# Pre-normalised graph layer with edge messages, row normalisation and residual output

A Trainium2 kernel in raw Bass, and a series of changes to it. Each change is traced through the code, then its result is given.

Each step handles one chunk of P * TD dense rows and one group of P * TE edges, and twelve steps make one unrolled loop body. The sync queue loads x rows, `same` and `srow` and stores results. Pool gathers source and destination rows of x several steps ahead into twelve slots of `xs` and `xd`, and scatters finished edge rows three steps behind. VectorE computes row statistics, the segment scan, degree counts and the residual outputs; ScalarE does Relu, Sqrt and Square passes and PSUM copies; TensorE does the transposes, the products with w1 and w2, and the degree lookup in `pe_x`. Hand-placed counting semaphores order all of it, with wait values computed from the step by `Step`.

## The inputs

The reference program's inputs, by name, type and shape:

~~~text
x: float32 [100000, 128]
src: int32 [25000]
dst: int32 [25000]
L0_gnn_W1: float32 [128, 128]
L0_gnn_W2: float32 [128, 128]
~~~

## The kernel

This version passes the check below. Parts that the changes do not touch are left out, as marked.

~~~python
from contextlib import ExitStack
import numpy as np
import concourse.bass as bass
from concourse import mybir
ALU = mybir.AluOpType
ACT = mybir.ActivationFunctionType
AX = mybir.AxisListType
F32 = mybir.dt.float32
F16 = mybir.dt.float16
BF16 = mybir.dt.bfloat16
I32 = mybir.dt.int32
P = 128
D = 128
EPS = 1e-5
NORM_MIN = 1e-12
SLOPE = 0.2
TD = 16
TE = 4
TS = TD + 2 * TE
NQ = TD // 4
BUFS = 4
XBUFS = 12
UN = 12
class Step:
    def __init__(self, blk, r):
        self.blk, self.r = blk, r
    def __call__(self, d=0):
        return self.blk * UN + (self.r + d)
    def buf(self, d=0, n=BUFS):
        return (self.r + d) % n
    def dma(self, d=0, per=1, n=BUFS):
        return (self.blk * (UN // n) + ((self.r + d) // n + 1)) * (16 * per)
def gnn_preln_kernel(nc, x, src, dst, W1, W2, out):
    N = x.shape[0]
    E = src.shape[0]
    CH = P * TD
    STEPS = -(-N // CH)
    G = STEPS * TE
    assert G * P >= E and D == x.shape[1]
    LASTP = (N - (STEPS - 1) * CH) // TD
    assert (STEPS - 1) * CH + LASTP * TD == N
    Q = G // 2
    QW = 2 * P
    QF = E // QW
    QR = E - QF * QW
    assert QF == Q - 1 and 0 < QR < QW
    RW = G
    RL = E - (P - 1) * RW
    assert 0 < RL <= RW and 2 * RW + TE <= 512
    BEYOND = 1 << 17
    assert N < BEYOND
    PAD = float(1 << 20)
    AHEAD = 5
    LOOPS = (STEPS - 1 - AHEAD) // UN
    srcd = nc.dram_tensor("src_rows", [Q, QW], F32).ap()
    nfd = nc.dram_tensor("same_segment", [Q, QW], BF16).ap()
    unsortd = nc.dram_tensor("unsorted_rows", [Q, 1], F32).ap()
    GP = G * P
    CW = 4 * P
    padded = nc.dram_tensor("padded_edges", [2, GP], I32).ap()
    sdst = nc.dram_tensor("sorted_dst", [GP + 2, 1], I32).ap()
    ssrc = nc.dram_tensor("sorted_src", [GP + 2, 1], I32).ap()
    flagd = nc.dram_tensor("late_flag", [1, 1], I32).ap()
    lated = nc.dram_tensor("edge_rows", [Q * P, 2 * D], F32).ap()
    with ExitStack() as ctx:
        def sb(name, shape, dt=F32):
            return ctx.enter_context(nc.sbuf_tensor(name, shape, dt))
        def sem(name):
            return ctx.enter_context(nc.semaphore(name))
        def sems(name, n=BUFS):
            return [sem(f"{name}{i}") for i in range(n)]
        ident = sb("ident", [P, P])
        nident = sb("nident", [P, P])
# ... lines 74 to 80 left out
        ct = sb("ct", [P, 2, 4 * D])
        xs = sb("xs", [P, XBUFS, TE, D])
        xd = sb("xd", [P, XBUFS, TE, D])
        srow = sb("srow", [P, BUFS, TE * P])
        ge = sb("ge", [P, 2, 2, TE * P], F16)
        first = sb("first", [P, 1])
        ftab = sb("ftab", [P, 2, RW], F16)
        fcar = sb("fcar", [P, 1], F16)
        fcarf = sb("fcarf", [P, 1])
        s4 = sb("s4", [P, Q, 2])
        cnt = sb("cnt", [P, TE])
        deg = sb("deg", [P, TE])
        same = sb("same", [P, BUFS, TE * P], BF16)
        hs = sb("hs", [P, 2, TE, D])
        hd = sb("hd", [P, 2, TE, D])
        hdt = sb("hdt", [P, 2, TE * P])
        agg = sb("agg", [P, 2, TE * P])
        prod = sb("prod", [P, 2, TE * P])
        msg = sb("msg", [P, 2, TE * D])
        ye = sb("ye", [P, BUFS, TE * D])
        oe = sb("oe", [P, BUFS, TE, D])
        bst = sb("bst", [P, 2, TS * 3])
        mean = bst[:, :, 1::3]
        m2 = bst[:, :, 2::3]
        guard = sb("guard", [P, BUFS, TD + TE])
        sd = sb("sd", [P, 2 * TE])
        rs = sb("rs", [P, 2, 2 * TE])
        scs = sb("scs", [P, 2, 2 * TE])
        bia = sb("bia", [P, 2, 2 * TE])
        ss = sb("ss", [P, BUFS, TD + TE])
        d2 = sb("d2", [P, TD + 3 * TE])
        dd = sb("dd", [P, TD + 3 * TE])
        rd = sb("rd", [P, TD + 3 * TE])
        junk = sb("junk", [P, TD + TE, D], BF16)
        cjk = sb("cjk", [P, TE, RW], BF16)
        idx = sb("idx", [P, STEPS, 3, 2, 2], I32)
        idl = sb("idl", [P, Q, 2], I32)
        nd = sb("nd", [P, Q, 2])
        stage = sb("stage", [P, XBUFS, 2 * TE], I32)
        sstage = sb("sstage", [P, BUFS, TE], I32)
        lstage = sb("lstage", [P, 2, 2], I32)
        nf16 = sb("nf16", [Q, QW], BF16)
        rowi = sb("rowi", [Q, 2], I32)
        lim = sb("lim", [Q, 1])
# ... lines 125 to 136 left out
        iotai = oe[:, 0, :, :].rearrange("p t f -> p (t f)")[:, 0:QW].bitcast(I32)
        fdp = xo[:, 1, 5 * QW:5 * QW + 2 * RW].bitcast(I32).rearrange("p (a w) -> p a w", a=2)
        fdd = xo[:, 1, 5 * QW + 2 * RW:5 * QW + 3 * RW].bitcast(I32)
        masks = xin[:, 0, :].rearrange("p (k w) -> p k w", k=4)
        crow, crowf, cjunk, cio = (xin[:, 1, k * CW:(k + 1) * CW] for k in range(4))
# ... lines 142 to 150 left out
        pt = ctx.enter_context(nc.psum_tensor("pt", [P, 2, 512], F32))
        pu = ctx.enter_context(nc.psum_tensor("pu", [P, 2, 512], F32))
        pe_s = ctx.enter_context(nc.psum_tensor("pe_s", [P, 512], F32))
        pe_d = ctx.enter_context(nc.psum_tensor("pe_d", [P, 512], F32))
        pe_m = ctx.enter_context(nc.psum_tensor("pe_m", [P, 512], F32))
        pe_x = ctx.enter_context(nc.psum_tensor("pe_x", [P, 512], F32))
# ... lines 157 to 198 left out
        x_loaded2 = sems("x_loaded2_")
        same_loaded = sems("same_loaded")
        xs_got = sems("xs_got", XBUFS)
        xd_got = sems("xd_got", XBUFS)
        srow_loaded = sems("srow_loaded")
        ge_done = sem("ge_done")
        lk_done = sem("lk_done")
        cnt_done = sem("cnt_done")
        dg_chain = sem("dg_chain")
        dg_done = sem("dg_done")
        out_stored = sems("out_stored")
        late_stored = sems("late_stored")
        scattered = sems("scattered")
        staged = sem("staged")
        sstaged = sem("sstaged")
        bn_done = sem("bn_done")
        sd_ready = sem("sd_ready")
        rs_chain = sem("rs_chain")
        affine_ready = sem("affine_ready")
        relu_done = sem("relu_done")
        et_done = sem("et_done")
        hdt_done = sem("hdt_done")
# ... lines 221 to 229 left out
        y_done = sem("y_done")
        ss_done = sem("ss_done")
        d2_ready = sem("d2_ready")
        dd_ready = sem("dd_ready")
        rd_ready = sem("rd_ready")
# ... lines 235 to 238 left out
        def steps(eng, do, last):
            for i in range(UN):
                do(Step(0, i), i)
            with eng.Fori(1, LOOPS) as blk:
                for r in range(UN):
                    do(Step(blk, r), None)
            for i in range(LOOPS * UN, last + 1):
                do(Step(LOOPS, i - LOOPS * UN), i)
        def has(i, d):
            return i is None or 0 <= i + d < STEPS
        def chunk(t, s, i, d):
            if i is not None and i + d == STEPS - 1:
                return t[(STEPS - 1) * CH:N, :].rearrange("(p t) f -> p (t f)", t=TD), LASTP
            return t[bass.ds(s(d) * CH, CH), :].rearrange("(p t) f -> p (t f)", t=TD), P
        block = ctx.enter_context(nc.Block())
        @block.sync
        def _(sp):
# ... lines 256 to 268 left out
            for a, at in ((0, 0), (1, 1)):
                for lo, hi in ((0, 112), (112, P - 1)):
                    sp.dma_start(fdp[at + lo:at + hi, a, :], flat(dst, lo * RW, hi * RW, hi - lo)).then_inc(s_fd, 16)
            sp.dma_start(fdp[P - 1:P, 0, 0:RL], flat(dst, (P - 1) * RW, E, 1)).then_inc(s_fd, 16)
            sp.wait_ge(s_unsorted, 1)
            sp.dma_start(unsortd, ucol[:]).then_inc(s_udram, 16)
# ... lines 275 to 284 left out
            def load_srow(s, d):
                sp.dma_start(
                    srow[:, s.buf(d), :],
                    src_flat[bass.ds(s(d) * (TE * P), TE * P)].rearrange("(o w) -> o w", o=1).to_broadcast([P, TE * P]),
                ).then_inc(srow_loaded[s.buf(d)], 16)
            for i in range(3):
                load_srow(Step(0, 0), i)
            def do(s, i):
                if has(i, 0):
                    if has(i, -4):
                        sp.wait_ge(f_done, s(-3))
                    src_rows, np_ = chunk(x, s, i, 0)
                    for half, loaded in enumerate((x_loaded, x_loaded2)):
                        f = slice(half * TD * D // 2, (half + 1) * TD * D // 2)
                        sp.dma_start(xin[0:np_, s.buf(), f], src_rows[:, f]).then_inc(loaded[s.buf()], 16)
                    sp.dma_start(
                        same[:, s.buf(), :],
                        same_flat[bass.ds(s() * (TE * P), TE * P)].rearrange("(o w) -> o w", o=1).to_broadcast([P, TE * P]),
                    ).then_inc(same_loaded[s.buf()], 16)
                if has(i, 3):
                    if has(i, -1):
                        sp.wait_ge(ge_done, s())
                    load_srow(s, 3)
                if has(i, -4):
                    sp.wait_ge(f_done, s(-3))
                    dst_rows, np_ = chunk(out, s, i, -4)
                    sp.dma_start(dst_rows, xo[0:np_, s.buf(-4, 2), :]).then_inc(out_stored[s.buf(-4)], 16)
                    sp.dma_start(lated[bass.ds(s(-4) * (2 * P), 2 * P), :].rearrange("(h p) w -> p h w", h=2),
                                 oe[:, s.buf(-4), :, :].rearrange("p (h t) f -> p h (t f)", h=2)
                                 ).then_inc(late_stored[s.buf(-4)], 16)
# ... lines 315 to 320 left out
        def _(pool):
# ... lines 322 to 329 left out
            with pool.If(unsorted > 0):
# ... lines 331 to 346 left out
                def load_chunk(c):
                    pool.dma_start(crowi, padded[0, bass.ds(c * CW, CW)].rearrange("(o w) -> o w", o=1)
                                   .to_broadcast([P, CW])).then_inc(u_row, 16)
# ... lines 350 to 355 left out
                def stage_group(g, b):
                    pool.tensor_copy(estage[:, b, :], ecol[:, bass.ds(g, 1), :].rearrange("p o c -> p (o c)")
                                     ).then_inc(u_staged, 1)
                def put_group(g, b, first=False, last=False):
                    if not first:
                        pool.wait_ge(u_put, g * 32)
                    pool.wait_ge(u_staged, g + 1)
                    if not last:
                        stage_group(g + 1, 1 - b)
                    for c, to in ((1, sdst), (2, ssrc)):
                        pool.indirect_dma_start(
                            out=to, out_offset=bass.IndirectOffsetOnAxis(ap=estage[:, b, 0:1], axis=0),
                            in_=estage[:, b, c:c + 1], in_offset=None, bounds_check=end_limit, oob_is_err=False,
                        ).then_inc(u_put, 16)
# ... lines 370 to 386 left out
            def gather(to, rows, index, limit, done):
                pool.indirect_dma_start(out=to, out_offset=None, in_=rows,
                                        in_offset=bass.IndirectOffsetOnAxis(ap=index, axis=0),
                                        bounds_check=limit, oob_is_err=False).then_inc(done, 16)
            def scatter(rows, index, done):
                pool.indirect_dma_start(out=out, out_offset=bass.IndirectOffsetOnAxis(ap=index, axis=0),
                                        in_=rows, in_offset=None,
                                        bounds_check=row_limit, oob_is_err=False).then_inc(done, 16)
            def stage_gather(s, d):
                pool.tensor_copy(stage[:, s.buf(d, XBUFS), :],
                                 idx[:, bass.ds(s(d), 1), 0:2, :, :].rearrange("p o a q h -> p (o a q h)")
                                 ).then_inc(staged, 1)
            def stage_scatter(s, d):
                pool.tensor_copy(sstage[:, s.buf(d), :],
                                 idx[:, bass.ds(s(d), 1), 2:3, :, :].rearrange("p o a q h -> p (o a q h)")
                                 ).then_inc(sstaged, 1)
            def gather_rows(s, i, d):
                b = s.buf(d, XBUFS)
                if has(i, d - XBUFS):
                    pool.wait_ge(relu_done, s(d - XBUFS + 1))
                    pool.wait_ge(f_done, s(d - XBUFS + 1))
                after = d - XBUFS + 1
                if has(i, after):
                    used = s.buf(after, XBUFS)
                    pool.wait_ge(xs_got[used], s.dma(after, TE, XBUFS))
                    pool.wait_ge(xd_got[used], s.dma(after, TE, XBUFS))
                pool.wait_ge(staged, s(d + 1))
                if has(i, d + 1):
                    stage_gather(s, d + 1)
                for k in range(TE):
                    gather(xs[:, b, k, :], x, stage[:, b, k:k + 1], row_limit, xs_got[b])
                for k in range(TE):
                    gather(xd[:, b, k, :], x, stage[:, b, TE + k:TE + k + 1], row_limit, xd_got[b])
            stage_gather(Step(0, 0), 0)
            stage_scatter(Step(0, 0), 0)
            for i in range(AHEAD):
                gather_rows(Step(0, i), i, 0)
            def do(s, i):
                if has(i, AHEAD):
                    gather_rows(s, i, AHEAD)
                if has(i, -3):
                    b = s.buf(-3)
                    pool.wait_ge(f_done, s(-2))
                    pool.wait_ge(out_stored[b], s.dma(-3))
                    if has(i, -4):
                        pool.wait_ge(out_stored[s.buf(-4)], s.dma(-4))
                    if has(i, -6):
                        pool.wait_ge(scattered[s.buf(-6)], s.dma(-6, TE))
                    pool.wait_ge(sstaged, s(-2))
                    if has(i, -2):
                        stage_scatter(s, -2)
                    for k in range(TE):
                        scatter(oe[:, b, k, :], sstage[:, b, k:k + 1], scattered[b])
            steps(pool, do, STEPS + 2)
            for b in range(BUFS):
                n = len(range(b, STEPS, BUFS))
                pool.wait_ge(scattered[b], 16 * TE * n)
                pool.wait_ge(out_stored[b], 16 * n)
# ... lines 445 to 447 left out
            with pool.If(late > 0):
                def bring(q, b):
                    pool.tensor_copy(lstage[:, b, :], idl[:, bass.ds(q, 1), :].rearrange("p o h -> p (o h)")
                                     ).then_inc(lstaged, 1)
                    pool.dma_start(lrow[:, b, :], lated[bass.ds(q * P, P), :]).then_inc(late_got[b], 16)
                def put(q, b, times, first=False, last=False):
                    pool.wait_ge(late_got[b], times * 16 + 16)
                    if not first:
                        pool.wait_ge(late_put, q * 32)
                    pool.wait_ge(lstaged, q + 1)
                    if not last:
                        bring(q + 1, 1 - b)
                    for h in range(2):
                        scatter(lrow[:, b, h * D:(h + 1) * D], lstage[:, b, h:h + 1], late_put)
# ... lines 462 to 470 left out
        def _(dve):
            link = [0]
            def chain(ins):
                link[0] += 1
                ins.then_inc(s_ch, 1)
                dve.wait_ge(s_ch, link[0])
# ... lines 477 to 491 left out
            dve.wait_ge(s_ident, 1)
            dve.tensor_scalar(nident[:], ident[:], -1.0, None, ALU.mult).then_inc(s_const, 1)
            dve.wait_ge(s_nat, 16 * 9)
            dve.scalar_tensor_tensor(flf, nat[:, 1, :], 0.0, nat[:, 0, :], ALU.add, ALU.is_gt, accum_out=ucol[:]
# ... lines 496 to 524 left out
            with dve.If(unsorted > 0):
                ulink = [0]
                def uchain(ins, after=0):
                    ulink[0] += 1
                    ins.then_inc(u_ch, 1)
                    dve.wait_ge(u_ch, ulink[0] + after)
# ... lines 531 to 544 left out
                with dve.Fori(0, GP // CW) as c:
# ... lines 546 to 548 left out
                    dve.wait_ge(u_used, c + 1)
                    dve.tensor_copy(thr[:, bass.ds(c * 4, 4)], dcf[:, bass.ds(c * 4, 4)]).then_inc(u_ch, 1)
                    with dve.Fori(0, G) as g:
                        dve.wait_ge(u_ch, c * each + g + (before + 1))
                        dve.tensor_scalar(cjunk, crowf, thr[:, bass.ds(g, 1)], None, ALU.is_lt, ALU.add,
                                          accum_out=cacc[:, bass.ds(g, 1)]).then_inc(u_ch, 1)
                    for k in range(4):
                        dve.wait_ge(u_ch, c * each + (before + 1 + G + k))
                        dve.scalar_tensor_tensor(cjunk, crowf, dcf[:, bass.ds(c * 4 + k, 1)], masks[:, k, :],
                                                 ALU.is_equal, ALU.mult, accum_out=tie[:, k:k + 1]).then_inc(u_ch, 1)
                    dve.wait_ge(u_ch, c * each + (before + 1 + G + 4))
                    dve.tensor_tensor(rank, rank, cacc, ALU.add).then_inc(u_ch, 1)
                    dve.wait_ge(u_ch, c * each + (before + 2 + G + 4))
                    dve.tensor_tensor(rank[:, bass.ds(c * 4, 4)], rank[:, bass.ds(c * 4, 4)], tie, ALU.add
                                      ).then_inc(u_ch, 1)
                dve.wait_ge(u_ch, GP // CW * each + before)
                dve.tensor_scalar(ecol[:, :, 0], rank, 1.0, None, ALU.add).then_inc(u_rank, 1)
                dve.wait_ge(u_rank, 1)
                dve.wait_ge(u_back, 96)
# ... lines 568 to 574 left out
            chain(dve.tensor_tensor_scan(rows[0:1, 3, 0:Q], rows[0:1, 1, 0:Q], rows[0:1, 0, 0:Q], 0.0,
                                         ALU.mult, ALU.add))
            dve.tensor_tensor(rows[0:1, 4, 1:Q], rows[0:1, 2, 1:Q], rows[0:1, 3, 0:Q - 1], ALU.mult).then_inc(s_carryrow, 1)
            dve.wait_ge(s_carry, 1)
            chain(dve.tensor_copy(flr[:], pe_d[0:Q, 0:1]))
# ... lines 580 to 583 left out
            dve.tensor_copy(endc[:, 5:6], cloc[:, 0:1])
            dve.tensor_scalar(endc[:, 6:7], cloc[:, 0:1], 0.0, None, ALU.is_equal).then_inc(s_firstc, 1)
            chain(dve.tensor_scalar(fsm, cloc, 0.0, None, ALU.is_equal))
            dve.wait_ge(s_firsts, 1)
            for k in range(2):
                last = dve.tensor_copy(rows[0:1, 6 + k, 0:Q], pe_s[0:1, k * P:k * P + Q])
            chain(last)
            dve.tensor_tensor_scan(rows[0:1, 8, Q - 1::-1], rows[0:1, 7, Q - 1::-1], rows[0:1, 6, Q - 1::-1], 0.0,
                                   ALU.mult, ALU.add).then_inc(s_totalrow, 1)
            dve.wait_ge(s_totals, 1)
            chain(dve.tensor_copy(flr[:], pe_d[0:Q, 0:1]))
            dve.scalar_tensor_tensor(natf[:, 7, :], fsm, flr[:, 0:1], cloc, ALU.mult, ALU.add
                                     ).then_inc(s_natf, 1)
            dve.wait_ge(s_turn, 1)
            for h in range(2):
                for a in range(5):
# ... lines 600 to 602 left out
                    elif a == 3:
                        dve.tensor_copy(idl[:, :, h], col)
                    else:
                        last = dve.tensor_copy(nd[:, :, h], col)
                dve.tensor_scalar(s4[:, :, h], turned[0][:, h * P:h * P + Q], 0.25, None, ALU.mult)
            last.then_inc(s_idx, 1)
            dve.wait_ge(s_fd, 16 * 5)
            chain(dve.tensor_scalar(fdp[:], fdp[:], BEYOND, None, ALU.min))
            chain(dve.tensor_copy(first[:], fdp[:, 0, 0:1]))
            chain(dve.memset(first[0:1, :], -1.0))
            dve.tensor_scalar(cjk[:, 0, :], fdp[:, 1, :], first[:, 0:1], None, ALU.is_equal, ALU.add, accum_out=fcarf[:])
            chain(dve.tensor_tensor(fdd, fdp[:, 0, :], fdp[:, 1, :], ALU.subtract))
            dve.tensor_copy(fcar[:], fcarf[:])
            dve.tensor_scalar(fdp[:, 0, :], fdd, 7, None, ALU.logical_shift_right)
            chain(dve.tensor_scalar(fdp[:, 1, :], fdd, 127, None, ALU.bitwise_and))
            dve.tensor_scalar(ftab[:, 0, :], fdp[:, 0, :], 32.0, None, ALU.mult)
            dve.tensor_scalar(ftab[:, 1, :], fdp[:, 1, :], 0.25, None, ALU.mult).then_inc(s_ftab, 1)
            ndf = nd[:].rearrange("p q h -> p (q h)")
            s4f = s4[:].rearrange("p q h -> p (q h)")
            def row_masks(s, d, i=None):
                h = s.buf(d, 2)
                dve.wait_ge(srow_loaded[s.buf(d)], s.dma(d))
                if i is None or i + d >= 2:
                    dve.wait_ge(lk_done, s(d - 1) * 2)
                dve.tensor_scalar(ge[:, h, 0, :], srow[:, s.buf(d), :], first[:, 0:1], None, ALU.is_ge)
                dve.tensor_scalar(ge[:, h, 1, :], srow[:, s.buf(d), :], first[:, 0:1], None, ALU.is_equal
                                  ).then_inc(ge_done, 1)
            def count_pair(s, d, half):
                dve.wait_ge(lk_done, s(d) * 2 + (half + 1))
                for k in range(2):
                    last = dve.tensor_scalar(cjk[:, half * 2 + k, :], pe_x[:, k * RW:(k + 1) * RW],
                                             s4f[:, bass.ds(s(d) * TE + (half * 2 + k), 1)], None,
                                             ALU.is_equal, ALU.add, accum_out=cnt[:, half * 2 + k:half * 2 + k + 1])
                last.then_inc(cnt_done, 1)
            def degrees(s, d):
                dve.wait_ge(cnt_done, s(d) * 2 + 2)
                dve.scalar_tensor_tensor(deg[:], cnt[:], 1.0, pe_x[:, 2 * RW:2 * RW + TE], ALU.max, ALU.add
                                         ).then_inc(dg_chain, 1)
                dve.wait_ge(dg_chain, s(d + 1))
                dve.tensor_tensor(d2[:, TD + TE:TD + 2 * TE], deg[:], ndf[:, bass.ds(s(d) * TE, TE)], ALU.mult
                                  ).then_inc(dg_done, 1)
            for d in range(2):
                row_masks(Step(0, 0), d, 0)
            for half in range(2):
                count_pair(Step(0, 0), 0, half)
            degrees(Step(0, 0), 0)
            row_masks(Step(0, 0), 2, 0)
            for half in range(2):
                count_pair(Step(0, 0), 1, half)
            dve.wait_ge(dd_ready, 1)
            dve.reciprocal(rd[:], dd[:]).then_inc(rd_ready, 1)
            degrees(Step(0, 0), 1)
            def row_pair(s, d, at, rows):
                return dve.bn_stats(bst[:, s.buf(d, 2), at * 3:(at + 2) * 3], rows)
            def stats_dense(s, d):
                b = s.buf(d)
                dve.wait_ge(x_loaded[b], s.dma(d))
                for t in range(0, TD, 2):
                    if t == TD // 2:
                        dve.wait_ge(x_loaded2[b], s.dma(d))
                    row_pair(s, d, t, xin[:, b, t * D:(t + 2) * D].rearrange("p (r f) -> p f r", r=2))
            def stats_edges(s, d):
                e = s.buf(d, XBUFS)
                dve.wait_ge(xs_got[e], s.dma(d, TE, XBUFS))
                for t in range(0, TE, 2):
                    row_pair(s, d, TD + t, xs[:, e, t:t + 2, :].rearrange("p r f -> p f r"))
                dve.wait_ge(xd_got[e], s.dma(d, TE, XBUFS))
                for t in range(0, TE, 2):
                    last = row_pair(s, d, TD + TE + t, xd[:, e, t:t + 2, :].rearrange("p r f -> p f r"))
                last.then_inc(bn_done, 1)
            def stats_guard(s, d):
                dve.wait_ge(bn_done, s(d + 1))
                dve.tensor_scalar(guard[:, s.buf(d), 0:TD], m2[:, s.buf(d, 2), 0:TD], NORM_MIN * NORM_MIN / D,
                                  EPS * NORM_MIN * NORM_MIN, ALU.mult, ALU.add)
            def out_edges(s, first, last):
                b, e = s.buf(-2), s.buf(-2, XBUFS)
                for t in range(first, last):
                    dve.scalar_tensor_tensor(oe[:, b, t, :], ye[:, b, t * D:(t + 1) * D], rd[:, TD + t:TD + t + 1],
                                             xd[:, e, t, :], ALU.mult, ALU.add)
            def out_dense(s):
                b = s.buf(-2)
                for t in range(TD):
                    f = slice(t * D, (t + 1) * D)
                    last = dve.scalar_tensor_tensor(xo[:, s.buf(-2, 2), f], ybuf[:, b, f], rd[:, t:t + 1],
                                                    xin[:, b, f], ALU.mult, ALU.add)
                return last
            for piece in (stats_dense, stats_edges, stats_guard):
                piece(Step(0, 0), 0)
            def do(s, i):
                if has(i, -1):
# ... lines 693 to 697 left out
                    if i == 1:
                        start = 0.0
                    else:
                        dve.wait_ge(scan_done, s(-1))
                        start = agg[:, hp, TE * P - 1:TE * P]
                    dve.tensor_tensor_scan(agg[:, h, :], same[:, b, :], pe_s[:], start, ALU.mult, ALU.add
                                           ).then_inc(scan_done, 1)
                if has(i, 0):
                    e, h = s.buf(0, XBUFS), s.buf(0, 2)
                    dve.wait_ge(sd_ready, s(1))
                    if has(i, -2):
                        dve.wait_ge(relu_done, s(-1))
                    dve.reciprocal(rs[:, h, :], sd[:]).then_inc(rs_chain, 1)
                if has(i, -1):
                    hh = s.buf(-1, 2)
                    dve.wait_ge(scan_done, s())
                    dve.wait_ge(hdt_done, s())
                    dve.tensor_tensor(prod[:, hh, :], agg[:, hh, :], hdt[:, hh, :], ALU.mult).then_inc(prod_done, 1)
                if has(i, 0):
                    dve.wait_ge(rs_chain, s() * 2 + 1)
                    dve.wait_ge(rd_ready, s(1))
                    dve.tensor_tensor(scs[:, h, :], rs[:, h, :], rd[:, TD + TE:TD + 3 * TE], ALU.mult).then_inc(rs_chain, 1)
                    dve.wait_ge(rs_chain, s() * 2 + 2)
                    dve.scalar_tensor_tensor(bia[:, h, :], mean[:, h, TD:TS], -1.0, scs[:, h, :], ALU.mult, ALU.mult
                                             ).then_inc(affine_ready, 1)
                if has(i, -1):
                    yb = ybuf[:, s.buf(-1), :]
                    dve.wait_ge(u_evac, s() * NQ)
                    dve.scalar_tensor_tensor(yb, yb, SLOPE, yb, ALU.mult, ALU.max).then_inc(y_done, 1)
                if has(i, -2):
                    dve.wait_ge(ss_done, s(-1))
                    dve.tensor_tensor(d2[:, 0:TD + TE], ss[:, s.buf(-2), :], guard[:, s.buf(-2), :], ALU.max
                                      ).then_inc(d2_ready, 1)
                if has(i, 2):
                    count_pair(s, 2, 0)
                if has(i, 1):
                    if has(i, -1):
                        dve.wait_ge(t_done, s() * NQ)
                    stats_dense(s, 1)
                    stats_edges(s, 1)
                dve.wait_ge(dd_ready, s(2))
                dve.reciprocal(rd[:], dd[:]).then_inc(rd_ready, 1)
                if has(i, 1):
                    stats_guard(s, 1)
# ... lines 742 to 745 left out
                        dve.wait_ge(late_stored[s.buf(-2)], s.dma(-6))
                    out_edges(s, 0, TE)
                    if has(i, -4):
                        dve.wait_ge(out_stored[s.buf(-4)], s.dma(-4))
                    out_dense(s).then_inc(f_done, 1)
                if has(i, 2):
                    count_pair(s, 2, 1)
                if has(i, 3):
                    row_masks(s, 3)
                if has(i, 2):
                    degrees(s, 2)
                if has(i, -1):
                    mb = msg[:, s.buf(-1, 2), :]
                    dve.wait_ge(msg_done, s())
                    dve.scalar_tensor_tensor(ye[:, s.buf(-1), :], mb, SLOPE, mb, ALU.mult, ALU.max
                                             ).then_inc(ye_done, 1)
            steps(dve, do, STEPS + 1)
        @block.scalar
        def _(act):
            act.wait_ge(dg_done, 1)
            act.activation(dd[:], d2[:], ACT.Sqrt).then_inc(dd_ready, 1)
            def do(s, i):
                def relu_quarter(q):
                    act.wait_ge(t_done, s() * NQ + (q + 1))
                    if q >= 2 or has(i, -1):
                        act.wait_ge(m_done, s() * NQ + (q - 1))
                    act.activation(ct[:, q % 2, :], pt[:, q % 2, :], ACT.Relu).then_inc(t_evac, 1)
                def copy_quarter(q):
                    act.wait_ge(m_done, s() * NQ + (q + 1))
                    act.copy(ybuf[:, s.buf(), q * 512:(q + 1) * 512], pu[:, q % 2, :]).then_inc(u_evac, 1)
                def relu_rows(to, rows, scale, bias):
                    for t in range(TE):
                        last = act.activation(to[:, t, :], rows[:, t, :], ACT.Relu, bias=bias[:, t:t + 1],
                                              scale=scale[:, t:t + 1])
                    return last
                def squares(first, last):
                    b = s.buf(-1)
                    for t in range(first, last):
                        act.activation(junk[:, t, :], ybuf[:, b, t * D:(t + 1) * D], ACT.Square,
                                       accum_out=ss[:, b, t:t + 1])
                if has(i, 0):
                    act.wait_ge(bn_done, s(1))
                    if has(i, -1):
                        act.wait_ge(affine_ready, s())
                    act.activation(sd[:], m2[:, s.buf(0, 2), TD:TS], ACT.Sqrt, scale=1.0 / D, bias=eps[:, 0:1]
                                   ).then_inc(sd_ready, 1)
                if has(i, -1):
# ... lines 793 to 803 left out
                if has(i, -2):
                    b = s.buf(-2)
                    act.wait_ge(ye_done, s(-1))
                    for t in range(TE):
                        last = act.activation(junk[:, TD + t, :], ye[:, b, t * D:(t + 1) * D], ACT.Square,
                                              accum_out=ss[:, b, TD + t:TD + t + 1])
                    last.then_inc(ss_done, 1)
                if has(i, 0):
                    e, h = s.buf(0, XBUFS), s.buf(0, 2)
                    act.wait_ge(affine_ready, s(1))
                    if has(i, -2):
                        act.wait_ge(et_done, s(-1))
                    relu_rows(hs[:, h], xs[:, e], scs[:, h], bia[:, h, 0:TE])
                    relu_quarter(2)
                    copy_quarter(1)
                if has(i, -2):
                    act.wait_ge(d2_ready, s(-1))
                if has(i, 1):
                    act.wait_ge(dg_done, s(2))
                act.wait_ge(rd_ready, s(1))
                act.activation(dd[:], d2[:], ACT.Sqrt).then_inc(dd_ready, 1)
                if has(i, 0):
                    relu_rows(hd[:, h], xd[:, e], scs[:, h, TE:2 * TE], bia[:, h, TE:2 * TE]).then_inc(relu_done, 1)
                    relu_quarter(3)
                    copy_quarter(2)
                if has(i, -1):
                    act.wait_ge(y_done, s())
                    squares(0, 4)
                    act.wait_ge(em_done, s())
                    if has(i, -3):
                        act.wait_ge(ye_done, s(-2))
                    act.copy(msg[:, s.buf(-1, 2), :], pe_m[:]).then_inc(msg_done, 1)
# ... lines 836 to 841 left out
        def _(pe):
# ... lines 843 to 858 left out
                    last = pe.transpose(turned[a][:, h * P:h * P + Q], natf[:, row, h * P:(h + 1) * P], ident[0:Q, 0:Q])
            last.then_inc(s_turn, 1)
            pe.wait_ge(s_idx, 1)
            pe.wait_ge(s_ftab, 1)
            pe.wait_ge(s_w, 32)
            def lookup(s, d, half, i=None):
                h = s.buf(d, 2)
                if half == 0:
                    pe.wait_ge(ge_done, s(d + 1))
                    if i is None or i + d > 0:
                        pe.wait_ge(dg_chain, s(d))
                if half or i is None or i + d > 0:
                    pe.wait_ge(cnt_done, s(d) * 2 + half)
                for k in range(2):
                    edges = slice((half * 2 + k) * P, (half * 2 + k + 1) * P)
                    for part in range(2):
                        last = pe.matmul(pe_x[:, k * RW:(k + 1) * RW], ge[:, h, 0, edges], ftab[:, part, :],
                                         start=part == 0, stop=part == 1)
                if half:
                    for k in range(TE):
                        last = pe.matmul(pe_x[:, 2 * RW + k:2 * RW + k + 1], ge[:, h, 1, k * P:(k + 1) * P], fcar[:],
                                         start=True, stop=True)
                last.then_inc(lk_done, 1)
            for d in range(2):
                for half in range(2):
                    lookup(Step(0, 0), d, half, 0)
            def do(s, i):
                def turn_quarter(q):
                    if q >= 2 or has(i, -1):
                        pe.wait_ge(t_evac, s() * NQ + (q - 1))
                    for t in range(4):
                        f = slice(t * D, (t + 1) * D)
                        col = q * 4 + t
                        pe.matmul(pt[:, q % 2, f], xin[:, s.buf(), col * D:(col + 1) * D], ident[:],
                                  is_transpose=True, start=True, stop=False)
                        last = pe.matmul(pt[:, q % 2, f], mean[:, s.buf(0, 2), col:col + 1].to_broadcast([P, D]),
                                         nident[:], start=False, stop=True)
                    last.then_inc(t_done, 1)
                def mul_quarter(q):
                    pe.wait_ge(t_evac, s() * NQ + (q + 1))
                    if q >= 2 or has(i, -1):
                        pe.wait_ge(u_evac, s() * NQ + (q - 1))
                    for t in range(4):
                        f = slice(t * D, (t + 1) * D)
                        last = pe.matmul(pu[:, q % 2, f], ct[:, q % 2, f], w1[:], start=True, stop=True)
                    last.then_inc(m_done, 1)
                if has(i, 0):
                    pe.wait_ge(bn_done, s(1))
                    turn_quarter(0)
                    turn_quarter(1)
                    mul_quarter(0)
                if has(i, 2):
                    lookup(s, 2, 0)
                if has(i, 0):
                    turn_quarter(2)
                    mul_quarter(1)
                    turn_quarter(3)
                if has(i, -1):
                    h = s.buf(-1, 2)
                    pe.wait_ge(hdt_done, s())
                    pe.wait_ge(prod_done, s())
                    if has(i, -2):
                        pe.wait_ge(msg_done, s(-1))
                    for t in range(TE):
                        f = slice(t * D, (t + 1) * D)
                        pe.matmul(pe_m[:, f], hdt[:, h, f], w1[:], start=True, stop=False)
                        pe.matmul(pe_m[:, f], agg[:, h, f], w1[:], start=False, stop=False)
                        last = pe.matmul(pe_m[:, f], prod[:, h, f], w2[:], start=False, stop=True)
                    last.then_inc(em_done, 1)
                if has(i, 2):
                    lookup(s, 2, 1)
                if has(i, 0):
                    mul_quarter(2)
                    mul_quarter(3)
                    h = s.buf(0, 2)
                    pe.wait_ge(relu_done, s(1))
                    if has(i, -1):
                        pe.wait_ge(scan_done, s())
                        pe.wait_ge(hdt_done, s())
                    for t in range(TE):
                        f = slice(t * D, (t + 1) * D)
                        pe.transpose(pe_s[:, f], hs[:, h, t, :], ident[:])
                        last = pe.transpose(pe_d[:, f], hd[:, h, t, :], ident[:])
                    last.then_inc(et_done, 1)
            steps(pe, do, STEPS)
def kernel(**inputs):
# ... lines 945 to 948 left out
    for name in ("x", "src", "dst", "L0_gnn_W1", "L0_gnn_W2"):
        a = np.ascontiguousarray(inputs[name])
        arrays[f"in_{name}"] = a
        args.append(nc.dram_tensor(f"in_{name}", a.shape, mybir.dt.from_np(a.dtype), kind="ExternalInput").ap())
    out = nc.dram_tensor("out", arrays["in_x"].shape, F32, kind="ExternalOutput").ap()
# ... lines 954 to 957 left out
~~~

## The check

Each version is built for the chip and then run in the instruction-level simulator with its race detector on. The run must end, and the outputs must be finite and agree with the reference within bounds. A version can fail by a data race (a PSUM bank conflict among them), a semaphore race, a deadlock, NaN or inf, wrong values, a read of memory that it has not written, or a refusal by the build. The simulator fills memory that was never written with NaN and refuses most reads of bytes that still belong to an earlier tile.

## Change 1, to the kernel above

This one passes the check and is taken as given; some later changes start from it.

~~~diff
--- before.py
+++ after.py
@@ -50,7 +50,9 @@
     BEYOND = 1 << 17
     assert N < BEYOND
     PAD = float(1 << 20)
-    AHEAD = 5
+    EARLY = XBUFS - 3
+    SKIPS = (4, 8)
+    AHEAD = EARLY - len(SKIPS)
     LOOPS = (STEPS - 1 - AHEAD) // UN
     srcd = nc.dram_tensor("src_rows", [Q, QW], F32).ap()
     nfd = nc.dram_tensor("same_segment", [Q, QW], BF16).ap()
@@ -105,12 +107,12 @@
         guard = sb("guard", [P, BUFS, TD + TE])
         sd = sb("sd", [P, 2 * TE])
         rs = sb("rs", [P, 2, 2 * TE])
-        scs = sb("scs", [P, 2, 2 * TE])
+        scs = sb("scs", [P, 2, TE])
         bia = sb("bia", [P, 2, 2 * TE])
         ss = sb("ss", [P, BUFS, TD + TE])
-        d2 = sb("d2", [P, TD + 3 * TE])
-        dd = sb("dd", [P, TD + 3 * TE])
-        rd = sb("rd", [P, TD + 3 * TE])
+        d2 = sb("d2", [P, TD + 2 * TE])
+        dd = sb("dd", [P, TD + 2 * TE])
+        rd = sb("rd", [P, TD + 2 * TE])
         junk = sb("junk", [P, TD + TE, D], BF16)
         cjk = sb("cjk", [P, TE, RW], BF16)
         idx = sb("idx", [P, STEPS, 3, 2, 2], I32)
@@ -716,18 +718,22 @@
                 if has(i, 0):
                     dve.wait_ge(rs_chain, s() * 2 + 1)
                     dve.wait_ge(rd_ready, s(1))
-                    dve.tensor_tensor(scs[:, h, :], rs[:, h, :], rd[:, TD + TE:TD + 3 * TE], ALU.mult).then_inc(rs_chain, 1)
+                    dve.tensor_tensor(scs[:, h, :], rs[:, h, 0:TE], rd[:, TD + TE:TD + 2 * TE], ALU.mult
+                                      ).then_inc(rs_chain, 1)
+                    dve.scalar_tensor_tensor(bia[:, h, TE:2 * TE], mean[:, h, TD + TE:TS], -1.0, rs[:, h, TE:2 * TE],
+                                             ALU.mult, ALU.mult)
+                if has(i, -2):
+                    dve.wait_ge(ss_done, s(-1))
+                    dve.tensor_tensor(d2[:, 0:TD + TE], ss[:, s.buf(-2), :], guard[:, s.buf(-2), :], ALU.max
+                                      ).then_inc(d2_ready, 1)
+                if has(i, 0):
                     dve.wait_ge(rs_chain, s() * 2 + 2)
-                    dve.scalar_tensor_tensor(bia[:, h, :], mean[:, h, TD:TS], -1.0, scs[:, h, :], ALU.mult, ALU.mult
-                                             ).then_inc(affine_ready, 1)
+                    dve.scalar_tensor_tensor(bia[:, h, 0:TE], mean[:, h, TD:TD + TE], -1.0, scs[:, h, :],
+                                             ALU.mult, ALU.mult).then_inc(affine_ready, 1)
                 if has(i, -1):
                     yb = ybuf[:, s.buf(-1), :]
                     dve.wait_ge(u_evac, s() * NQ)
                     dve.scalar_tensor_tensor(yb, yb, SLOPE, yb, ALU.mult, ALU.max).then_inc(y_done, 1)
-                if has(i, -2):
-                    dve.wait_ge(ss_done, s(-1))
-                    dve.tensor_tensor(d2[:, 0:TD + TE], ss[:, s.buf(-2), :], guard[:, s.buf(-2), :], ALU.max
-                                      ).then_inc(d2_ready, 1)
                 if has(i, 2):
                     count_pair(s, 2, 0)
                 if has(i, 1):
@@ -823,7 +829,7 @@
                 act.wait_ge(rd_ready, s(1))
                 act.activation(dd[:], d2[:], ACT.Sqrt).then_inc(dd_ready, 1)
                 if has(i, 0):
-                    relu_rows(hd[:, h], xd[:, e], scs[:, h, TE:2 * TE], bia[:, h, TE:2 * TE]).then_inc(relu_done, 1)
+                    relu_rows(hd[:, h], xd[:, e], rs[:, h, TE:2 * TE], bia[:, h, TE:2 * TE]).then_inc(relu_done, 1)
                     relu_quarter(3)
                     copy_quarter(2)
                 if has(i, -1):
~~~

## Change 2, on top of change 1

~~~diff
--- before.py
+++ after.py
@@ -207,7 +207,6 @@
         lk_done = sem("lk_done")
         cnt_done = sem("cnt_done")
         dg_chain = sem("dg_chain")
-        dg_done = sem("dg_done")
         out_stored = sems("out_stored")
         late_stored = sems("late_stored")
         scattered = sems("scattered")
@@ -421,11 +420,12 @@
                     gather(xd[:, b, k, :], x, stage[:, b, TE + k:TE + k + 1], row_limit, xd_got[b])
             stage_gather(Step(0, 0), 0)
             stage_scatter(Step(0, 0), 0)
-            for i in range(AHEAD):
+            for i in range(EARLY):
                 gather_rows(Step(0, i), i, 0)
             def do(s, i):
-                if has(i, AHEAD):
-                    gather_rows(s, i, AHEAD)
+                ahead = AHEAD if i is None or i >= UN else EARLY - sum(j <= i for j in SKIPS)
+                if has(i, ahead) and i not in SKIPS:
+                    gather_rows(s, i, ahead)
                 if has(i, -3):
                     b = s.buf(-3)
                     pool.wait_ge(f_done, s(-2))
@@ -641,19 +641,17 @@
                 dve.scalar_tensor_tensor(deg[:], cnt[:], 1.0, pe_x[:, 2 * RW:2 * RW + TE], ALU.max, ALU.add
                                          ).then_inc(dg_chain, 1)
                 dve.wait_ge(dg_chain, s(d + 1))
-                dve.tensor_tensor(d2[:, TD + TE:TD + 2 * TE], deg[:], ndf[:, bass.ds(s(d) * TE, TE)], ALU.mult
-                                  ).then_inc(dg_done, 1)
+                return dve.tensor_tensor(d2[:, TD + TE:TD + 2 * TE], deg[:], ndf[:, bass.ds(s(d) * TE, TE)], ALU.mult)
             for d in range(2):
                 row_masks(Step(0, 0), d, 0)
             for half in range(2):
                 count_pair(Step(0, 0), 0, half)
-            degrees(Step(0, 0), 0)
+            degrees(Step(0, 0), 0).then_inc(d2_ready, 1)
             row_masks(Step(0, 0), 2, 0)
             for half in range(2):
                 count_pair(Step(0, 0), 1, half)
             dve.wait_ge(dd_ready, 1)
             dve.reciprocal(rd[:], dd[:]).then_inc(rd_ready, 1)
-            degrees(Step(0, 0), 1)
             def row_pair(s, d, at, rows):
                 return dve.bn_stats(bst[:, s.buf(d, 2), at * 3:(at + 2) * 3], rows)
             def stats_dense(s, d):
@@ -724,8 +722,10 @@
                                              ALU.mult, ALU.mult)
                 if has(i, -2):
                     dve.wait_ge(ss_done, s(-1))
-                    dve.tensor_tensor(d2[:, 0:TD + TE], ss[:, s.buf(-2), :], guard[:, s.buf(-2), :], ALU.max
-                                      ).then_inc(d2_ready, 1)
+                    last = dve.tensor_tensor(d2[:, 0:TD + TE], ss[:, s.buf(-2), :], guard[:, s.buf(-2), :], ALU.max)
+                if has(i, 1):
+                    last = degrees(s, 1)
+                last.then_inc(d2_ready, 1)
                 if has(i, 0):
                     dve.wait_ge(rs_chain, s() * 2 + 2)
                     dve.scalar_tensor_tensor(bia[:, h, 0:TE], mean[:, h, TD:TD + TE], -1.0, scs[:, h, :],
@@ -758,8 +758,6 @@
                     count_pair(s, 2, 1)
                 if has(i, 3):
                     row_masks(s, 3)
-                if has(i, 2):
-                    degrees(s, 2)
                 if has(i, -1):
                     mb = msg[:, s.buf(-1, 2), :]
                     dve.wait_ge(msg_done, s())
@@ -768,7 +766,7 @@
             steps(dve, do, STEPS + 1)
         @block.scalar
         def _(act):
-            act.wait_ge(dg_done, 1)
+            act.wait_ge(d2_ready, 1)
             act.activation(dd[:], d2[:], ACT.Sqrt).then_inc(dd_ready, 1)
             def do(s, i):
                 def relu_quarter(q):
@@ -822,10 +820,7 @@
                     relu_rows(hs[:, h], xs[:, e], scs[:, h], bia[:, h, 0:TE])
                     relu_quarter(2)
                     copy_quarter(1)
-                if has(i, -2):
-                    act.wait_ge(d2_ready, s(-1))
-                if has(i, 1):
-                    act.wait_ge(dg_done, s(2))
+                act.wait_ge(d2_ready, s(2))
                 act.wait_ge(rd_ready, s(1))
                 act.activation(dd[:], d2[:], ACT.Sqrt).then_inc(dd_ready, 1)
                 if has(i, 0):
~~~

The change starts EARLY gathers up front, skips two steps, moves degrees into the d2 update of the next step, and replaces dg_done with d2_ready. Two things are to be checked: whether every row group is gathered once, into free xs and xd slots, across SKIPS, and whether degrees can raise dg_chain and d2_ready without needing PE or act work that waits on them.

The prologue issues groups 0 to 8. Steps 0 to 3 have ahead 9 and issue 9 to 12, step 4 issues none, steps 5 to 7 have ahead 8 and issue 13 to 15, step 8 issues none, steps 9 to 11 issue 16 to 18 and step 12 issues 19. For group g from 12 on, `gather_rows` waits for `relu_done` and `f_done` at g - 11, the hs and hd passes and outputs of group g - 12, which held the slot. Each group is gathered once, into a free slot.

`degrees(s, 1)` waits for `cnt_done` at 2s + 4. VectorE itself raised that: the prologue counts groups 0 and 1, and step s - 1 counts both halves of group s + 1. TensorE first needs `dg_chain` at s + 2 in `lookup(s, 2, 0)`, after that group's lookup. `ss_done` stands ahead of `degrees`, and act raises it ahead of `relu_quarter(2)`, whose transposes follow that lookup, and of `act.wait_ge(d2_ready, s(2))`.

`d2_ready` is 1 after the prologue and rises once per step, so step s gives s + 2, act's number. The `dd_ready` wait of the previous step keeps `d2` unread when it is rewritten. No circle forms.

Verdict: it passes the check.

Result: the version passed the check.

## Change 3, on top of change 2

~~~diff
--- before.py
+++ after.py
@@ -114,7 +114,7 @@
         dd = sb("dd", [P, TD + 2 * TE])
         rd = sb("rd", [P, TD + 2 * TE])
         junk = sb("junk", [P, TD + TE, D], BF16)
-        cjk = sb("cjk", [P, TE, RW], BF16)
+        cjk = sb("cjk", [P, RW], BF16)
         idx = sb("idx", [P, STEPS, 3, 2, 2], I32)
         idl = sb("idl", [P, Q, 2], I32)
         nd = sb("nd", [P, Q, 2])
@@ -612,7 +612,7 @@
             chain(dve.tensor_scalar(fdp[:], fdp[:], BEYOND, None, ALU.min))
             chain(dve.tensor_copy(first[:], fdp[:, 0, 0:1]))
             chain(dve.memset(first[0:1, :], -1.0))
-            dve.tensor_scalar(cjk[:, 0, :], fdp[:, 1, :], first[:, 0:1], None, ALU.is_equal, ALU.add, accum_out=fcarf[:])
+            dve.tensor_scalar(cjk[:], fdp[:, 1, :], first[:, 0:1], None, ALU.is_equal, ALU.add, accum_out=fcarf[:])
             chain(dve.tensor_tensor(fdd, fdp[:, 0, :], fdp[:, 1, :], ALU.subtract))
             dve.tensor_copy(fcar[:], fcarf[:])
             dve.tensor_scalar(fdp[:, 0, :], fdd, 7, None, ALU.logical_shift_right)
@@ -632,7 +632,7 @@
             def count_pair(s, d, half):
                 dve.wait_ge(lk_done, s(d) * 2 + (half + 1))
                 for k in range(2):
-                    last = dve.tensor_scalar(cjk[:, half * 2 + k, :], pe_x[:, k * RW:(k + 1) * RW],
+                    last = dve.tensor_scalar(cjk[:], pe_x[:, k * RW:(k + 1) * RW],
                                              s4f[:, bass.ds(s(d) * TE + (half * 2 + k), 1)], None,
                                              ALU.is_equal, ALU.add, accum_out=cnt[:, half * 2 + k:half * 2 + k + 1])
                 last.then_inc(cnt_done, 1)
@@ -866,8 +866,6 @@
                 h = s.buf(d, 2)
                 if half == 0:
                     pe.wait_ge(ge_done, s(d + 1))
-                    if i is None or i + d > 0:
-                        pe.wait_ge(dg_chain, s(d))
                 if half or i is None or i + d > 0:
                     pe.wait_ge(cnt_done, s(d) * 2 + half)
                 for k in range(2):
@@ -876,6 +874,8 @@
                         last = pe.matmul(pe_x[:, k * RW:(k + 1) * RW], ge[:, h, 0, edges], ftab[:, part, :],
                                          start=part == 0, stop=part == 1)
                 if half:
+                    if i is None or i + d > 0:
+                        pe.wait_ge(dg_chain, s(d))
                     for k in range(TE):
                         last = pe.matmul(pe_x[:, 2 * RW + k:2 * RW + k + 1], ge[:, h, 1, k * P:(k + 1) * P], fcar[:],
                                          start=True, stop=True)
~~~

The change shrinks cjk to a single row that every count writes, and moves the dg_chain wait in lookup to just before the carry matmuls. Two things are to be checked: whether half 0 of lookup may write pe_x while degrees may still read its carry columns, and whether successive writes of cjk in count_pair are ordered as the race detector requires.

After group 0, `lookup` for group 1, half 0 waits for `ge_done` at 2 and `cnt_done` at 2. `degrees(Step(0, 0), 0)` waits for the same `cnt_done` value and reads the carry columns of `pe_x`, one 2 KiB bank. With the `dg_chain` wait moved to half 1, nothing orders that matmul behind the read. This is a real bank collision, but it needs `cnt_done` at 2, so both halves of group 0 must be counted first.

The first `count_pair` waits for `lk_done` at 1. Its k = 0 pass writes all of `cjk[:]` without an increment, and its k = 1 pass writes the same RW columns without a wait; only the second carries `then_inc(cnt_done, 1)`. In the version it starts from, `half * 2 + k` gave each pass its own row. The `lk_done` wait covers VectorE work up to group 0's `row_masks`, through `ge_done`, and nothing covers the k = 0 pass.

The two writes therefore race while `cnt_done` is still 0, before the collision. On a chip this one would do no harm: the counts go through `accum_out` to separate columns of `cnt`, and `cjk` takes only the comparison mask, which no printed line reads.

Verdict: it fails with a data race.

Result: the version failed with a data race.

~~~text
RaceCondition: Single-core race (core 0)
WRITE(cjk) without proper synchronization with prior op WRITE(cjk) which is DVE instruction #85, but this WRITE is only synchronized with DVE instructions through #82.
Prior Instruction I-2373 : DVE TensorScalarPtr wait:S[lk_done]>=1 out=[dt.bfloat16@cjk_set:[[196, 128], [1, 196]], dt.float32@cnt_set:[[4, 128], [1, 1]]] in=[dt.float32@pe_x_set:[[512, 128], [1, 196]], dt.float32@s4_set:[[196, 128], [1, 1]]] op0=AluOpType.is_equal reverse0=False op1=AluOpType.add reverse1=False apply_transpose=False is_tensor_scalar_addr=False is_scalar_tensor_tensor=False is_tensor_tensor_scan=False negate_second_output=False 
[cut]
~~~

## Change 4, on top of change 1

~~~diff
--- before.py
+++ after.py
@@ -421,11 +421,12 @@
                     gather(xd[:, b, k, :], x, stage[:, b, TE + k:TE + k + 1], row_limit, xd_got[b])
             stage_gather(Step(0, 0), 0)
             stage_scatter(Step(0, 0), 0)
-            for i in range(AHEAD):
+            for i in range(EARLY):
                 gather_rows(Step(0, i), i, 0)
             def do(s, i):
-                if has(i, AHEAD):
-                    gather_rows(s, i, AHEAD)
+                ahead = AHEAD if i is None or i >= UN else EARLY - sum(j <= i for j in SKIPS)
+                if has(i, ahead) and i not in SKIPS:
+                    gather_rows(s, i, ahead)
                 if has(i, -3):
                     b = s.buf(-3)
                     pool.wait_ge(f_done, s(-2))
~~~

The change issues EARLY gathers before the step loop and lets the lead fall to AHEAD by issuing none at the steps in SKIPS. Two things are to be checked: whether each row group is gathered exactly once and in order through the skips and into the loop, and whether the waits in gather_rows protect the reused xs, xd and stage slots at every lead.

The prologue issues groups 0 to 8 with d = 0. Steps 0 to 3 use ahead 9 and issue 9 to 12. At step 4 ahead is 8, which would name 12 again, and the step is in SKIPS. Steps 5 to 7 issue 13 to 15. At step 8 ahead is 7, which would name 15 again, and is skipped. Steps 9 to 11 issue 16 to 18, and the loop's step 12 with AHEAD = 7 issues 19. No group is missed or repeated, and the order rises by one.

The waits in `gather_rows` depend on s + d only. Group g waits for `relu_done` and `f_done` at g - 11, so group g - 12 has had its hs and hd passes and its outputs; the first case is group 12 at step 3, which needs both at 1. Groups 0 to 11 are issued by then, enough for the statistics of group 3 in VectorE's step 2.

Staging g + 1 rewrites the slot of group g - 11 in `stage`, behind `xs_got` and `xd_got` at 64 per use, four gathers of 16. The wait for `staged` at g + 1 matches one staging per issued group, so every slot is free when written.

Verdict: it passes the check.

Result: the version passed the check.

## Change 5, to the kernel above

~~~diff
--- before.py
+++ after.py
@@ -50,7 +50,9 @@
     BEYOND = 1 << 17
     assert N < BEYOND
     PAD = float(1 << 20)
-    AHEAD = 5
+    EARLY = XBUFS - 3
+    SKIPS = (4, 8)
+    AHEAD = EARLY - len(SKIPS)
     LOOPS = (STEPS - 1 - AHEAD) // UN
     srcd = nc.dram_tensor("src_rows", [Q, QW], F32).ap()
     nfd = nc.dram_tensor("same_segment", [Q, QW], BF16).ap()
~~~

The change defines EARLY and SKIPS and derives AHEAD from them, so that gathers run seven steps ahead instead of five and LOOPS is computed from the new value. Two things are to be checked: whether the relu_done and f_done waits in gather_rows cover the last readers of the xs and xd slots being refilled, and whether LOOPS keeps every looped step's accesses below STEPS.

At lead 7, step s gathers group s + 7 into the slot of group s - 5, and `gather_rows` waits for `relu_done` and `f_done` at s - 4. `relu_done` sits on the last hd row of group s - 5, which reads `xd`; its hs pass, which reads `xs`, is earlier on ScalarE's queue, a strict FIFO by the Trainium skill's PSUM page. That step began with `act.wait_ge(bn_done, s(1))`, so the statistics had read both. `out_edges` reads `xd` at `s.buf(-2, XBUFS)` ahead of the `f_done` increment. The staging slot of group s + 8 is that of s - 4, and `xs_got` and `xd_got` are waited for there at 64 per use. Every reader is covered.

LOOPS * 12 is at most STEPS - 8, and the tail starts at `LOOPS * UN`, so the last looped step is at most STEPS - 9. Its gather names group STEPS - 2 at most, and `stage_gather(s, d + 1)` reads `idx` at STEPS - 1 at most. The looped steps start at 12, so the slot group s - 5 is never negative. The tail checks each offset through `has`, and all accesses stay below STEPS.

Verdict: it passes the check.

Result: the version passed the check.
